# Moving the expert-aggregate evacuation to ScalarE, giving the weight transposes their own PSUM bank, and sharing the last tiles' work with VectorE

A Trainium2 kernel in raw Bass, reviewed for correctness before it was run.

## The reference

~~~python
import numpy as np
import jax
import jax.numpy as jnp
def _softmax(x, axis=-1):
    return jax.nn.softmax(x, axis=axis)
def _gelu(x):
    return jax.nn.gelu(x, approximate=True)
def _silu(x):
    return jax.nn.silu(x)
def _sigmoid(x):
    return jax.nn.sigmoid(x)
def _layernorm(x, axis=-1, eps=1e-05):
    m = jnp.mean(x, axis=axis, keepdims=True)
    v = jnp.var(x, axis=axis, keepdims=True)
    return (x - m) / jnp.sqrt(v + eps)
def _scatter_add(tgt, idx, src, axis=0):
    return tgt.at[idx].add(src)
def _segment_sum(src, seg, n):
    return jax.ops.segment_sum(src, seg, n)
kernel_name = 'mk_adaln_ffn_d1_seqx_r8_603a12'
def setup_inputs(seed: int=0):
    np.random.seed(seed)
    _w = jnp.asarray
    def _rec_inputs():
        import jax
        import jax.numpy as jnp
        _rk = jax.random.key(seed)
        x = -0.000125 + 0.9999 * jax.random.normal(jax.random.fold_in(_rk, 1), (128, 32, 512), jnp.float32)
        _lenS = 32 - jax.random.randint(jax.random.fold_in(_rk, 7), (128,), 0, max(1, 32 // 4) + 1, jnp.int32)
        _lenS2 = 32 - jax.random.randint(jax.random.fold_in(_rk, 8), (128,), 0, max(1, 32 // 4) + 1, jnp.int32)
        cond_128 = 0.0061147 + 1.02565 * jax.random.normal(jax.random.fold_in(_rk, 11), (128, 128), jnp.float32)
        return (x, cond_128)
    x, cond_128 = _rec_inputs()
    def _L0_cond_setup():
        import jax, jax.numpy as jnp
        import numpy as np
        K = 8
        T = 1.0
        D_EMBD = 128
        IN_C = 32
        OUT_C = 32
        BS = 32
        H = 512
        HID = 128
        key = jax.random.key(seed)
        ks = jax.random.split(key, 10)
        s = lambda fan_in: 1.0 / np.sqrt(fan_in)
        return {'x': jax.random.normal(ks[0], (BS, IN_C, H), dtype=jnp.float32), 'embedding': jax.random.normal(ks[1], (BS, D_EMBD), dtype=jnp.float32), 'W0': jax.random.normal(ks[2], (D_EMBD, HID), dtype=jnp.float32) * s(D_EMBD), 'b0': jnp.zeros((HID,), dtype=jnp.float32), 'W1': jax.random.normal(ks[3], (HID, HID), dtype=jnp.float32) * s(HID), 'b1': jnp.zeros((HID,), dtype=jnp.float32), 'W2': jax.random.normal(ks[4], (HID, K), dtype=jnp.float32) * s(HID), 'b2': jnp.zeros((K,), dtype=jnp.float32), 'weight': jax.random.normal(ks[5], (K, OUT_C, IN_C, 1), dtype=jnp.float32) * s(IN_C), 'bias_k': jax.random.normal(ks[6], (K, OUT_C), dtype=jnp.float32) * 0.1}
    _L0_cond_all = _L0_cond_setup()
    _L0_cond_in = {k: v for k, v in _L0_cond_all.items() if k in ('W0', 'b0', 'W1', 'b1', 'W2', 'b2', 'weight', 'bias_k')}
    del _L0_cond_all
    def _L0_ffn_setup():
        import jax, jax.numpy as jnp
        import numpy as np
        S_BITS = 3
        E_BITS = 4
        GROUP = 32
        HID = 512
        FFN = 1376
        B, S = (4, 256)
        def mx_qdq(x, s_bits=S_BITS, e_bits=E_BITS, group=GROUP):
            bias = 2 ** (e_bits - 1) - 1
            shp = x.shape
            xg = x.reshape(*shp[:-1], shp[-1] // group, group)
            tiny = jnp.float32(1e-30)
            amax = jnp.max(jnp.abs(xg), axis=-1, keepdims=True)
            shared_exp = jnp.floor(jnp.log2(jnp.maximum(amax, tiny))) - bias
            scale = jnp.exp2(shared_exp)
            xs = xg / scale
            p = jnp.clip(jnp.floor(jnp.log2(jnp.maximum(jnp.abs(xs), tiny))), 1 - bias, bias)
            step = jnp.exp2(p - s_bits)
            q = jnp.round(xs / step) * step
            maxval = jnp.exp2(jnp.float32(bias)) * (2.0 - 2.0 ** (-s_bits))
            q = jnp.clip(q, -maxval, maxval)
            dq = (q * scale).reshape(shp)
            return x + jax.lax.stop_gradient(dq - x)
        def mx_linear(x, w):
            return jnp.einsum('bsh,oh->bso', mx_qdq(x), mx_qdq(w))
        key = jax.random.key(seed)
        k1, k2, k3, k4 = jax.random.split(key, 4)
        return {'x': jax.random.normal(k1, (B, S, HID), dtype=jnp.float32), 'w_gate': jax.random.normal(k2, (FFN, HID), dtype=jnp.float32) * 0.02, 'w_up': jax.random.normal(k3, (FFN, HID), dtype=jnp.float32) * 0.02, 'w_down': jax.random.normal(k4, (HID, FFN), dtype=jnp.float32) * 0.02}
    _L0_ffn_all = _L0_ffn_setup()
    _L0_ffn_in = {k: v for k, v in _L0_ffn_all.items() if k in ('w_gate', 'w_up', 'w_down')}
    del _L0_ffn_all
    return {'x': x, 'cond_128': cond_128, 'L0_cond_W0': _L0_cond_in['W0'], 'L0_cond_b0': _L0_cond_in['b0'], 'L0_cond_W1': _L0_cond_in['W1'], 'L0_cond_b1': _L0_cond_in['b1'], 'L0_cond_W2': _L0_cond_in['W2'], 'L0_cond_b2': _L0_cond_in['b2'], 'L0_cond_weight': _L0_cond_in['weight'], 'L0_cond_bias_k': _L0_cond_in['bias_k'], 'L0_ffn_w_gate': _L0_ffn_in['w_gate'], 'L0_ffn_w_up': _L0_ffn_in['w_up'], 'L0_ffn_w_down': _L0_ffn_in['w_down']}
def reference(x, cond_128, L0_cond_W0, L0_cond_b0, L0_cond_W1, L0_cond_b1, L0_cond_W2, L0_cond_b2, L0_cond_weight, L0_cond_bias_k, L0_ffn_w_gate, L0_ffn_w_up, L0_ffn_w_down):
    import jax
    import jax.numpy as jnp
    def _L0_cond_ref(x, embedding, W0, b0, W1, b1, W2, b2, weight, bias_k):
        import jax, jax.numpy as jnp
        import numpy as np
        K = 8
        T = 1.0
        D_EMBD = 128
        IN_C = 32
        OUT_C = 32
        BS = 32
        H = 512
        HID = 128
        h = jax.nn.gelu(embedding @ W0 + b0, approximate=False)
        h = jax.nn.gelu(h @ W1 + b1, approximate=False)
        att = jax.nn.softmax((h @ W2 + b2) / T, axis=-1)
        agg_w = jnp.einsum('bk,koi->boi', att, weight[..., 0])
        agg_b = att @ bias_k
        out = jnp.einsum('boi,bih->boh', agg_w, x) + agg_b[:, :, None]
        return out
    def _L0_ffn_ref(x, w_gate, w_up, w_down):
        import jax, jax.numpy as jnp
        import numpy as np
        S_BITS = 3
        E_BITS = 4
        GROUP = 32
        HID = 512
        FFN = 1376
        B, S = (4, 256)
        def mx_qdq(x, s_bits=S_BITS, e_bits=E_BITS, group=GROUP):
            bias = 2 ** (e_bits - 1) - 1
            shp = x.shape
            xg = x.reshape(*shp[:-1], shp[-1] // group, group)
            tiny = jnp.float32(1e-30)
            amax = jnp.max(jnp.abs(xg), axis=-1, keepdims=True)
            shared_exp = jnp.floor(jnp.log2(jnp.maximum(amax, tiny))) - bias
            scale = jnp.exp2(shared_exp)
            xs = xg / scale
            p = jnp.clip(jnp.floor(jnp.log2(jnp.maximum(jnp.abs(xs), tiny))), 1 - bias, bias)
            step = jnp.exp2(p - s_bits)
            q = jnp.round(xs / step) * step
            maxval = jnp.exp2(jnp.float32(bias)) * (2.0 - 2.0 ** (-s_bits))
            q = jnp.clip(q, -maxval, maxval)
            dq = (q * scale).reshape(shp)
            return x + jax.lax.stop_gradient(dq - x)
        def mx_linear(x, w):
            return jnp.einsum('bsh,oh->bso', mx_qdq(x), mx_qdq(w))
        g = mx_linear(x, w_gate)
        u = mx_linear(x, w_up)
        return mx_linear(jax.nn.silu(g) * u, w_down)
    x = x + _L0_ffn_ref(_L0_cond_ref(x, cond_128, L0_cond_W0, L0_cond_b0, L0_cond_W1, L0_cond_b1, L0_cond_W2, L0_cond_b2, L0_cond_weight, L0_cond_bias_k), L0_ffn_w_gate, L0_ffn_w_up, L0_ffn_w_down)
    return x
_drawn_inputs = setup_inputs
def setup_inputs(seed=0):
    import zlib
    import numpy as np
    out = dict(_drawn_inputs(seed))
    spreads = {'L0_cond_b0': (0.0, 0.8), 'L0_cond_b1': (0.0, 0.8), 'L0_cond_b2': (0.0, 0.8)}
    factors = {'cond_128': 8.0,
     'L0_cond_W0': 8.0,
     'L0_cond_W1': 8.0,
     'L0_cond_W2': 8.0,
     'L0_cond_weight': 4.733,
     'L0_cond_bias_k': 8.0,
     'L0_ffn_w_gate': 4.815,
     'L0_ffn_w_up': 4.639,
     'L0_ffn_w_down': 4.638}
    for name, (base, spread) in spreads.items():
        noise = np.random.default_rng([zlib.crc32(name.encode()), seed]).standard_normal(out[name].shape)
        drawn = base * np.exp(spread * noise) if base else spread * noise
        out[name] = jnp.asarray(drawn.astype(out[name].dtype))
    for name, factor in factors.items():
        out[name] = (out[name] * factor).astype(out[name].dtype)
    return out
~~~

## The kernel before

This version passed the check below.

~~~python
import concourse.bass as bass
from concourse import mybir
from contextlib import ExitStack
P = 128
GROUP = 32
B, C, D = 128, 32, 512
BT = P // C
TILES = B // BT
K = 8
OQ = P // (BT * K)
F = 1376
FG = F // GROUP
SLICES = [16, 16, 11]
OFF = [0, 512, 1024]
DG = D // GROUP
DC = D // P
FC = (F + P - 1) // P
FP = FC * P
ROWS = (F + P - 1) // P
LAST = F - (ROWS - 1) * P
EXP16 = 0x7F80
MIN16 = 27 << 7
BIAS16 = 7 << 7
QMAX = 240.0
def adaln_mx_ffn(nc, x, cond, W0, b0, W1, b1, W2, b2, cw, cb, wg, wu, wd, out):
    f32, bf16, f8 = mybir.dt.float32, mybir.dt.bfloat16, mybir.dt.float8e4
    i32, i16 = mybir.dt.int32, mybir.dt.int16
    ALU, ACT, AX = mybir.AluOpType, mybir.ActivationFunctionType, mybir.AxisListType
    x_rows = x.rearrange("(t b) c d -> (b c) t d", b=BT)
    out_rows = out.rearrange("(t b) c d -> (b c) t d", b=BT)
    with ExitStack() as ctx:
        def sb(name, shape, dt):
            return ctx.enter_context(nc.sbuf_tensor(name, shape, dt))
        def pb(name, shape, dt):
            return ctx.enter_context(nc.psum_tensor(name, shape, dt))
        def sem(name):
            return ctx.enter_context(nc.semaphore(name))
        X = sb("X", [P, TILES * D], f32)
        wgT = sb("wgT", [P, DC, F], bf16)
        wuT = sb("wuT", [P, DC, F], bf16)
        wdT = sb("wdT", [P, FC, D], bf16)
        RING = 6
        wnat = sb("wnat", [P, RING, 2, D], f32)
        dnat = sb("dnat", [P, DC, F], f32)
        wq8 = sb("wq8", [P, F], f8)
        wq16 = sb("wq16", [P, F], bf16)
        wd16 = sb("wd16", [P, 2, FP], bf16)
        wmax = sb("wmax", [P, FG], f32)
        wexp = sb("wexp", [P, FG], i16)
        wsc = sb("wsc", [P, 3, FG], bf16)
        winv = sb("winv", [P, FG], f32)
        identf = sb("identf", [P, P], f32)
        ident = sb("ident", [P, P], bf16)
        bdmask = sb("bdmask", [P, BT, C], f32)
        pick_t = sb("pick_t", [P, TILES], f32)
        pick_b = sb("pick_b", [P, BT], f32)
        condn = sb("condn", [P, P], f32)
        condT = sb("condT", [P, P], f32)
        w0s = sb("w0s", [P, P], f32)
        w1s = sb("w1s", [P, P], f32)
        w2s = sb("w2s", [P, K], f32)
        b0c = sb("b0c", [P, 1], f32)
        b1c = sb("b1c", [P, 1], f32)
        b2r = sb("b2r", [P, K], f32)
        h0T = sb("h0T", [P, P], f32)
        h1T = sb("h1T", [P, P], f32)
        logit = sb("logit", [P, K], f32)
        lmax = sb("lmax", [P, 1], f32)
        eatt = sb("eatt", [P, K], f32)
        esum = sb("esum", [P, 1], f32)
        erec = sb("erec", [P, 1], f32)
        att = sb("att", [P, K], f32)
        attm = sb("attm", [P, OQ, BT, K], f32)
        attR = sb("attR", [P, OQ, TILES], f32)
        cwbd = sb("cwbd", [P, C // OQ, P], f32)
        cbbd = sb("cbbd", [BT * K, P], f32)
        aggT = sb("aggT", [P, TILES, C], f32)
        abias = sb("abias", [P, TILES], f32)
        bd = sb("bd", [P, BT, C], f32)
        c32 = sb("c32", [P, D], f32)
        xmax = sb("xmax", [P, DG], f32)
        xexp = sb("xexp", [P, DG], i16)
        xsc = sb("xsc", [P, DG], bf16)
        xinv = sb("xinv", [P, DG], f32)
        xq8 = sb("xq8", [P, D], f8)
        xq16 = sb("xq16", [P, D], bf16)
        xd16 = sb("xd16", [P, D], bf16)
        xT = sb("xT", [P, 2, DC, P], bf16)
        h32 = sb("h32", [P, 2, F], f32)
        hmax = sb("hmax", [P, FG], f32)
        hexp = sb("hexp", [P, FG], i16)
        hsc = sb("hsc", [P, 2, FG], bf16)
        hinv = sb("hinv", [P, FG], f32)
        hq8 = sb("hq8", [P, F], f8)
        hq16 = sb("hq16", [P, F], bf16)
        hd16 = sb("hd16", [P, FP], bf16)
        hT = sb("hT", [P, 2, FC, P], bf16)
        yo = sb("yo", [P, 2, D], f32)
        G = [pb(f"G{n}", [P, 512], f32) for n in range(2)]
        U = [pb(f"U{n}", [P, 512], f32) for n in range(2)]
        Y = pb("Y", [P, 512], f32)
        CP = pb("CP", [P, 512], f32)
        TA = pb("TA", [P, 1024], bf16)
        GB = G[0][:, :].bitcast(bf16)
        AGG, AGG_AT = 2, 5
        x_first, x_second, x_rest = sem("x_first"), sem("x_second"), sem("x_rest")
        cond_in, cwb_in = sem("cond_in"), sem("cwb_in")
        mlp_in = [sem(f"mlp_in{n}") for n in range(3)]
        w_in = [sem(f"w_in{n}") for n in range(RING)]
        d_in = [sem(f"d_in{n}") for n in range(4)]
        pool_c = sem("pool_c")
        logit_r = sem("logit_r")
        dve_c = sem("dve_c")
        act_c = sem("act_c")
        pe_c = sem("pe_c")
        wmax_r, wexp_r, wsc_r, winv_r = sem("wmax_r"), sem("wexp_r"), sem("wsc_r"), sem("winv_r")
        wa_r, wconv_r, wclamp_r, wq_r, wt_r, wt_out = (sem(n) for n in (
            "wa_r", "wconv_r", "wclamp_r", "wq_r", "wt_r", "wt_out"))
        wdt_r = [sem(f"wdt_r{n}") for n in range(2)]
        gu_r = sem("gu_r")
        silu_r = sem("silu_r")
        mul_r = sem("mul_r")
        hmax_r = sem("hmax_r")
        hexp_r, hsc_r, hinv_r = sem("hexp_r"), sem("hsc_r"), sem("hinv_r")
        ha_r = sem("ha_r")
        hconv_r, hclamp_r = sem("hconv_r"), sem("hclamp_r")
        hq_r = sem("hq_r")
        ht_r = sem("ht_r")
        y_r, y_out, yo_r = sem("y_r"), sem("y_out"), sem("yo_r")
        bd_r, c_r, c_out = sem("bd_r"), sem("c_r"), sem("c_out")
        xmax_r, xexp_r, xsc_r, xinv_r = sem("xmax_r"), sem("xexp_r"), sem("xsc_r"), sem("xinv_r")
        xa_r, xconv_r, xclamp_r, xq_r = sem("xa_r"), sem("xconv_r"), sem("xclamp_r"), sem("xq_r")
        xt_r = sem("xt_r")
        hclamp_go, xclamp_go, hconv_go, xconv_go, sp_go = (sem(n) for n in (
            "hclamp_go", "xclamp_go", "hconv_go", "xconv_go", "sp_go"))
        stored = [sem(f"stored{n}") for n in range(2)]
        block = ctx.enter_context(nc.Block())
        def gj(ap, g):
            return ap.rearrange("p (g j) -> p g j", g=g)
        def jg(ap, g):
            return ap.rearrange("p (j g) -> p g j", g=g)
        def per_group(ap, g):
            return ap.unsqueeze(2).broadcast_to([P, g, GROUP])
        def wide(ap):
            return ap[:, 0:1024].rearrange("p (s j g) -> p s j g", s=2, g=16)
        def wide_scale(ap):
            return ap[:, 0:32].rearrange("p (s g) -> p s g", s=2).unsqueeze(2).broadcast_to([P, 2, GROUP, 16])
        def tail(ap):
            return ap[:, 1024:F].rearrange("p (j g) -> p j g", g=SLICES[2])
        def tail_scale(ap):
            return ap[:, 32:FG].unsqueeze(1).broadcast_to([P, GROUP, SLICES[2]])
        def wide_groups(ap):
            return ap[:, 0:1024].rearrange("p (s j g) -> p s g j", s=2, g=16)
        def wide_natural(ap):
            return ap[:, 0:1024].rearrange("p (s g j) -> p s g j", s=2, g=16)
        def upper(ap):
            return ap.bitcast(i16).rearrange("p (n two) -> p n two", two=2)[:, :, 1]
        def pairs(n):
            return n + max(0, n - ROWS)
        class At:
            def __init__(self, base, reg=None):
                self.base, self.reg, self.par = base, reg, base % 2
            def lin(self, k, c):
                v = k * self.base + c
                return v if self.reg is None else self.reg * (2 * k) + v
            def has(self, d):
                return self.reg is not None or 0 <= self.base + d < TILES
        def wait(eng, s, at, k, c):
            if at.reg is not None or k * at.base + c > 0:
                eng.wait_ge(s, at.lin(k, c))
        def pass_waits(eng, s):
            eng.sem_inc(s, 1)
        START = (0, 1, 2, "logits", 3, "softmax", 4, "spread", 5, 6, 7, "aggregate", At(-3), 8)
        MIDDLE = START + (9, At(-2), 10, At(-1), 11, 12)
        SP_ORDER = MIDDLE + ("x 4", "x 8", "x 12", "x 16", 13, 14, "x 20", At(0), 15, "x 24", At(1), 16, At(2), "x 28")
        PE_ORDER = MIDDLE + (At(0), At(1), At(2))
        ACT_ORDER = MIDDLE + ("convert 12", "silu 0", "convert 13", At(0), "convert 14", At(1), At(2))
        POOL_ORDER = MIDDLE + (13, 14, At(0), At(1), At(2))
        DVE_ORDER = START + (9, At(-2), 10, "round -2", At(-1), 11, "round -1", 12, 13, 14, At(0), 15, At(1), 16,
                             At(2))
        def prologue(weights, events, step, order):
            events["mlp"]()
            for item in order:
                if isinstance(item, str) and item in events:
                    events[item]()
                elif isinstance(item, int):
                    weights(item)
                elif isinstance(item, At):
                    step(item)
        nothing = {name: lambda: None for name in ("mlp", "logits", "softmax", "spread", "aggregate")}
        def run(eng, step):
            step(At(3))
            with eng.Fori(0, (TILES - 8) // 2) as r:
                for u in range(2):
                    step(At(4 + u, r))
            for i in range(TILES - 4, TILES + 3):
                step(At(i))
        def scales(dve, mx, ex, sc, inv, mx_r, mx_n, ex_r, sc_r, inv_r, used_r, used_n, at, k):
            def exponent():
                wait(dve, mx_r, at, *mx_n)
                dve.tensor_scalar(ex, upper(mx), EXP16, None, ALU.bitwise_and).then_inc(ex_r, 1)
            def scale():
                wait(dve, ex_r, at, 1, k)
                dve.tensor_scalar(sc.bitcast(i16), ex, float(MIN16), float(-BIAS16), ALU.max, ALU.add).then_inc(sc_r, 1)
            def inverse():
                wait(dve, sc_r, at, 1, k)
                wait(dve, used_r, at, *used_n)
                dve.tensor_scalar(inv.bitcast(i32), sc.bitcast(i16), -65536.0, float(254 << 23),
                                  ALU.mult, ALU.add).then_inc(inv_r, 1)
            return exponent, scale, inverse
        @block.sync
        def _(sp):
            def load_rows(r):
                n = P if r < ROWS - 1 else LAST
                if r >= RING:
                    sp.wait_ge(wclamp_r, r - RING + 1)
                for m, w in enumerate((wg, wu)):
                    sp.dma_start(wnat[0:n, r % RING, m, :], w[r * P:r * P + n, :]).then_inc(w_in[r % RING], 16)
            def load_experts(bl):
                for q in range(OQ):
                    r = (q * BT + bl) * K
                    sp.dma_start(cwbd[r:r + K, :, C * bl:C * bl + C],
                                 cw[:, q * C // OQ:(q + 1) * C // OQ, :]).then_inc(cwb_in, 16)
                sp.dma_start(cbbd[K * bl:K * bl + K, C * bl:C * bl + C], cb).then_inc(cwb_in, 16)
            load_rows(0)
            sp.dma_start(w1s[:, :], W1).then_inc(mlp_in[1], 16)
            sp.dma_start(b1c[:, :], b1.rearrange("(p a) -> p a", a=1)).then_inc(mlp_in[1], 16)
            load_rows(1)
            sp.dma_start(w2s[:, :], W2).then_inc(mlp_in[2], 16)
            sp.dma_start(b2r[:, :], b2.rearrange("(a k) -> a k", a=1).broadcast_to([P, K])).then_inc(mlp_in[2], 16)
            for r in range(2, RING):
                load_rows(r)
            sp.wait_ge(pool_c, 8)
            for bl in range(BT):
                load_experts(bl)
                if bl == BT - 2:
                    load_rows(RING)
            sp.dma_start(X[:, 0:4 * D].rearrange("p (t d) -> p t d", d=D), x_rows[:, 0:4, :]).then_inc(x_first, 16)
            for r in range(RING + 1, ROWS):
                load_rows(r)
            for n in range(DC):
                sp.dma_start(dnat[:, n, :], wd[n * P:(n + 1) * P, :]).then_inc(d_in[n], 16)
            def load_x(n):
                sp.dma_start(X[:, n * D:(n + 4) * D].rearrange("p (t d) -> p t d", d=D),
                             x_rows[:, n:n + 4, :]).then_inc(x_second if n == 4 else x_rest, 16)
            def weights(n):
                if n - 2 >= ROWS:
                    sp.wait_ge(wq_r, pairs(n - 1))
                    c = (n - 2 - ROWS) * P
                    sp.dma_start_transpose(wdT[:, :, c:c + P], wd16[:, n % 2, :]).then_inc(wdt_r[n % 2], 16)
            def step(at):
                if at.has(1):
                    slot = (at.par + 1) % 2
                    wait(sp, xq_r, at, 1, 2)
                    pass_waits(sp, sp_go)
                    wait(sp, gu_r, at, 3, 0)
                    pass_waits(sp, sp_go)
                    sp.dma_start_transpose(xT[:, slot, :, :], xd16[:, :]).then_inc(xt_r, 16)
                if at.has(-1):
                    slot = (at.par + 1) % 2
                    if at.base == 1:
                        sp.wait_ge(pool_c, 14)
                    wait(sp, hq_r, at, 2, 0)
                    pass_waits(sp, sp_go)
                    wait(sp, y_r, at, 1, -2)
                    pass_waits(sp, sp_go)
                    sp.dma_start_transpose(hT[:, slot, :, :], hd16[:, :]).then_inc(ht_r, 16)
                if at.has(-3):
                    wait(sp, yo_r, at, 1, -2)
                    slot = (at.par + 1) % 2
                    sp.dma_start(out_rows[:, bass.ds(at.lin(1, -3), 1), :],
                                 yo[:, slot:slot + 1, :]).then_inc(stored[slot], 16)
            prologue(weights, {**nothing, **{f"x {n}": (lambda n=n: load_x(n)) for n in range(4, TILES, 4)}}, step,
                     SP_ORDER)
            run(sp, step)
            for n in range(2):
                sp.wait_ge(stored[n], 16 * (TILES // 2 + 1))
        @block.gpsimd
        def _(pool):
            pool.memset(wd16[:, :, F:FP], 0.0).then_inc(pool_c, 1)
            pool.memset(identf[:, :], 0.0).then_inc(pool_c, 1)
            pool.memset(ident[:, :], 0.0).then_inc(pool_c, 1)
            pool.wait_ge(pool_c, 3)
            pool.affine_select(out=identf[:, :], in_=identf[:, :], compare_op=ALU.not_equal, fill=1.0,
                               base=0, pattern=[[-1, P]], channel_multiplier=1).then_inc(pool_c, 1)
            pool.affine_select(out=ident[:, :], in_=ident[:, :], compare_op=ALU.not_equal, fill=1.0,
                               base=0, pattern=[[-1, P]], channel_multiplier=1).then_inc(pool_c, 1)
            pool.memset(cwbd[:, :, :], 0.0).then_inc(pool_c, 1)
            pool.memset(attR[:, :, :], 0.0).then_inc(pool_c, 1)
            pool.memset(cbbd[:, :], 0.0).then_inc(pool_c, 1)
            pool.memset(bdmask[:, :, :], 0.0).then_inc(pool_c, 1)
            pool.wait_ge(pool_c, 9)
            for bl in range(BT):
                pool.memset(bdmask[C * bl:C * bl + C, bl, :], 1.0).then_inc(pool_c, 1)
                pool.wait_ge(pool_c, 10 + bl)
            pool.memset(hd16[:, F:FP], 0.0).then_inc(pool_c, 1)
            def weights(n):
                if n >= ROWS + 4:
                    return
                pool.wait_ge(winv_r, n + 1)
                if n < ROWS:
                    v, g = wnat[:, n % RING, :, :].rearrange("p m (g j) -> p (m g) j", j=GROUP), 2 * DG
                else:
                    v, g = gj(dnat[:, n - ROWS, :], FG), FG
                pool.tensor_tensor(v, v, per_group(winv[:, 0:g], g), ALU.mult).then_inc(wa_r, 1)
            def step(at):
                if at.has(3):
                    if at.base == -3:
                        pool.wait_ge(dve_c, 11 + OQ)
                        pool.wait_ge(pool_c, 13)
                    wait(pool, c_r, at, 1, 3)
                    pool.tensor_tensor(bd[:, :, :], aggT[:, bass.ds(at.lin(1, 3), 1), :].broadcast_to([P, BT, C]),
                                       bdmask[:, :, :], ALU.mult).then_inc(bd_r, 1)
                if at.has(-1):
                    wait(pool, hinv_r, at, 1, 0)
                    h = h32[:, (at.par + 1) % 2, :]
                    pool.tensor_tensor(wide(h), wide(h), wide_scale(hinv[:, :]), ALU.mult).then_inc(ha_r, 1)
                    pool.tensor_tensor(tail(h), tail(h), tail_scale(hinv[:, :]), ALU.mult).then_inc(ha_r, 1)
                if at.has(2):
                    wait(pool, xinv_r, at, 1, 3)
                    v = gj(c32[:, :], DG)
                    pool.tensor_tensor(v, v, per_group(xinv[:, :], DG), ALU.mult).then_inc(xa_r, 1)
                if at.has(-3):
                    wait(pool, y_out, at, 1, -2)
                    slot = (at.par + 1) % 2
                    pool.tensor_tensor(yo[:, slot, :], yo[:, slot, :], X[:, bass.ds(at.lin(D, -3 * D), D)],
                                       ALU.add).then_inc(yo_r, 1)
            prologue(weights, nothing, step, POOL_ORDER)
            run(pool, step)
        @block.scalar
        def _(act):
            act.dma_start(condn[:, :], cond).then_inc(cond_in, 16)
            act.dma_start(w0s[:, :], W0).then_inc(mlp_in[0], 16)
            act.dma_start(b0c[:, :], b0.rearrange("(p a) -> p a", a=1)).then_inc(mlp_in[0], 16)
            def mlp():
                act.wait_ge(pe_c, 2)
                act.activation(h0T[:, :], Y[:, 0:P], ACT.Gelu, bias=b0c[:, 0:1]).then_inc(act_c, 1)
                act.wait_ge(pe_c, 3)
                act.activation(h1T[:, :], Y[:, 0:P], ACT.Gelu, bias=b1c[:, 0:1]).then_inc(act_c, 1)
            def logits():
                act.wait_ge(dve_c, 5)
                act.activation(eatt[:, :], logit[:, :], ACT.Exp, accum_out=esum[:, 0:1]).then_inc(act_c, 1)
            def convert(n):
                width = 2 * D if n < ROWS else F
                act.wait_ge(wclamp_r, pairs(n + 1))
                if n:
                    act.wait_ge(wq_r, pairs(n))
                act.activation(wq16[:, 0:width], wq8[:, 0:width], ACT.Copy).then_inc(wconv_r, 1)
            def weights(n):
                if n >= 1:
                    convert(n - 1)
                if n >= 2:
                    rows_out(n - 2)
            def rows_out(r):
                s = min(r // 4, 2)
                g, g0 = SLICES[s], 4 * r - OFF[s] // GROUP
                ng = min(4, g - g0)
                for m, (bank, wT) in enumerate(((TA, wgT), (GB, wuT))):
                    act.wait_ge(wt_r, 2 * r + m + 1)
                    dst = wT[:, :, OFF[s]:OFF[s] + g * GROUP].rearrange("p k (j g) -> p k g j", g=g)
                    act.activation(dst[:, :, g0:g0 + ng, :],
                                   bank[:, 0:DC * P].rearrange("p (k g j) -> p k g j", k=DC, g=4)[:, :, 0:ng, :],
                                   ACT.Copy).then_inc(wt_out, 1)
            def silu(at, s):
                wait(act, gu_r, at, 3, s + 1)
                wait(act, hclamp_r, at, 1, -1)
                o, w = OFF[s], SLICES[s] * GROUP
                act.activation(h32[:, at.par, o:o + w], G[(at.par + s) % 2][:, 0:w], ACT.Silu).then_inc(silu_r, 1)
            def step(at):
                if at.has(0) and at.base != 0:
                    silu(at, 0)
                if at.has(-3):
                    wait(act, y_r, at, 1, -2)
                    slot = (at.par + 1) % 2
                    n = 16 * ((at.base - 3) // 2 + 1)
                    act.wait_ge(stored[slot], n if at.reg is None else at.reg * 16 + n)
                    act.activation(yo[:, slot, :], Y[:, :], ACT.Copy).then_inc(y_out, 1)
                if at.has(0):
                    silu(at, 1)
                    silu(at, 2)
                if at.has(-1):
                    wait(act, hclamp_r, at, 1, 0)
                    wait(act, hq_r, at, 2, -2)
                    pass_waits(act, hconv_go)
                    act.activation(hq16[:, :], hq8[:, :], ACT.Copy).then_inc(hconv_r, 1)
                if at.has(3):
                    if at.base == -3:
                        act.wait_ge(dve_c, 11 + OQ)
                    wait(act, c_r, at, 1, 4)
                    wait(act, xclamp_r, at, 1, 3)
                    act.activation(c32[:, :], CP[:, :], ACT.Identity,
                                   bias=abias[:, bass.ds(at.lin(1, 3), 1)]).then_inc(c_out, 1)
                if at.has(2):
                    wait(act, xclamp_r, at, 1, 3)
                    wait(act, xq_r, at, 1, 2)
                    pass_waits(act, xconv_go)
                    act.activation(xq16[:, :], xq8[:, :], ACT.Copy).then_inc(xconv_r, 1)
            prologue(weights, {**nothing, "mlp": mlp, "logits": logits,
                               "convert 12": lambda: convert(12),
                               "silu 0": lambda: silu(At(0), 0), "convert 13": lambda: convert(13), "convert 14": lambda: convert(14)}, step, ACT_ORDER)
            run(act, step)
        @block.vector
        def _(dve):
            for n in range(2):
                dve.sem_inc(stored[n], 16)
            dve.wait_ge(pool_c, 5)
            ib = identf[:, :].rearrange("p (t b) -> p t b", b=BT)
            dve.tensor_reduce(pick_t[:, :], ib, AX.X, ALU.add).then_inc(dve_c, 1)
            dve.tensor_reduce(pick_b[:, :], ib.rearrange("p t b -> p b t"), AX.X, ALU.add).then_inc(dve_c, 1)
            def mlp():
                dve.wait_ge(pe_c, 1)
                dve.tensor_copy(condT[:, :], Y[:, 0:P]).then_inc(dve_c, 1)
            def logits():
                dve.wait_ge(pe_c, 4)
                dve.wait_ge(mlp_in[2], 32)
                dve.tensor_tensor(logit[:, :], Y[:, 0:K], b2r[:, :], ALU.add).then_inc(logit_r, 1)
                dve.wait_ge(logit_r, 1)
                dve.tensor_reduce(lmax[:, :], logit[:, :], AX.X, ALU.max).then_inc(dve_c, 1)
                dve.wait_ge(dve_c, 4)
                dve.tensor_scalar(logit[:, :], logit[:, :], lmax[:, 0:1], None, ALU.subtract).then_inc(dve_c, 1)
            def softmax():
                dve.wait_ge(act_c, 3)
                dve.reciprocal(erec[:, :], esum[:, :]).then_inc(dve_c, 1)
                dve.wait_ge(dve_c, 6)
                dve.tensor_scalar(att[:, :], eatt[:, :], erec[:, 0:1], None, ALU.mult).then_inc(dve_c, 1)
                dve.wait_ge(dve_c, 7)
                dve.tensor_tensor(attm[:, :, :, :].rearrange("p q b k -> p b q k"),
                                  att[:, :].unsqueeze(1).unsqueeze(1).broadcast_to([P, BT, OQ, K]),
                                  pick_b[:, :].unsqueeze(2).unsqueeze(3).broadcast_to([P, BT, OQ, K]),
                                  ALU.mult).then_inc(dve_c, 1)
            def spread():
                dve.wait_ge(pe_c, 5)
                dve.wait_ge(pool_c, 8)
                for q in range(OQ):
                    r = q * BT * K
                    dve.tensor_copy(attR[r:r + BT * K, q, :], Y[r:r + BT * K, 0:TILES]).then_inc(dve_c, 1)
            def aggregate():
                dve.wait_ge(pe_c, 6)
                outs = aggT[:, :, :].rearrange("p t (q o) -> p o q t", q=OQ)
                for n in range(2):
                    dve.tensor_copy(outs[:, 4 * n:4 * n + 4, :, :],
                                    U[n][:, :].rearrange("p (o q t) -> p o q t", q=OQ, t=TILES)).then_inc(dve_c, 1)
                dve.tensor_copy(abias[:, :], Y[:, 0:TILES]).then_inc(dve_c, 1)
            def tile_scales(n):
                down = n - ROWS
                g = 2 * DG if down < 0 else FG
                if down < 0:
                    dve.wait_ge(w_in[n % RING], 32 * (n // RING + 1))
                    src = wnat[:, n % RING, :, :].rearrange("p m (g j) -> p (m g) j", j=GROUP)
                else:
                    dve.wait_ge(d_in[down], 16)
                    src = gj(dnat[:, down, :], FG)
                dve.tensor_reduce(wmax[:, 0:g], src, AX.X, ALU.max, apply_absolute_value=True).then_inc(wmax_r, 1)
                return scales(dve, wmax[:, 0:g], wexp[:, 0:g], wsc[:, n % 3, 0:g], winv[:, 0:g], wmax_r, (1, 1),
                              wexp_r, wsc_r, winv_r, wa_r, (1, 0), At(n), 1)
            def round8(n):
                dve.wait_ge(wa_r, n + 1)
                if n:
                    dve.wait_ge(wconv_r, n)
                src = wnat[:, n % RING, :, :].rearrange("p m d -> p (m d)") if n < ROWS else dnat[:, n - ROWS, :]
                dve.tensor_scalar(wide_groups(wq8[:, :]), wide_natural(src), QMAX, -QMAX, ALU.min, ALU.max,
                                  saturate=False).then_inc(wclamp_r, 1)
                if n >= ROWS:
                    dve.tensor_scalar(jg(wq8[:, 1024:F], SLICES[2]), gj(src[:, 1024:F], SLICES[2]), QMAX, -QMAX, ALU.min, ALU.max,
                                      saturate=False).then_inc(wclamp_r, 1)
            def rescale(n):
                dve.wait_ge(wconv_r, n + 1)
                if n > 1:
                    dve.wait_ge(*((wt_r, 2 * (n - 1)) if n < ROWS + 2 else (wdt_r[n % 2], 16)))
                sc = wsc[:, n % 3, :]
                dve.tensor_tensor(wide(wd16[:, n % 2, :]), wide(wq16[:, :]), wide_scale(sc), ALU.mult).then_inc(wq_r, 1)
                if n >= ROWS:
                    dve.tensor_tensor(tail(wd16[:, n % 2, :]), tail(wq16[:, :]), tail_scale(sc), ALU.mult).then_inc(wq_r, 1)
            def weights(n):
                steps = tile_scales(n) if n < ROWS + 4 else ()
                for k, part in enumerate(steps):
                    part()
                    if k == 0 and n >= 2:
                        rescale(n - 2)
                if n >= ROWS + 4:
                    rescale(n - 2)
                if 1 <= n < ROWS + 5:
                    round8(n - 1)
            def mul(at, s):
                wait(dve, silu_r, at, 3, s + 1)
                o, w = OFF[s], SLICES[s] * GROUP
                dve.tensor_tensor(h32[:, at.par, o:o + w], h32[:, at.par, o:o + w], U[(at.par + s) % 2][:, 0:w],
                                  ALU.mult).then_inc(mul_r, 1)
            def round_x(at):
                wait(dve, xa_r, at, 1, 3)
                wait(dve, xconv_r, at, 1, 2)
                pass_waits(dve, xclamp_go)
                dve.tensor_scalar(jg(xq8[:, :], DG), gj(c32[:, :], DG), QMAX, -QMAX, ALU.min, ALU.max,
                                  saturate=False).then_inc(xclamp_r, 1)
            def step(at):
                h = h32[:, at.par, :]
                if at.has(1):
                    wait(dve, xconv_r, at, 1, 2)
                    wait(dve, xt_r, at, 16, 16)
                    dve.tensor_tensor(xd16[:, :].rearrange("p (j g) -> p j g", g=DG),
                                      xq16[:, :].rearrange("p (j g) -> p j g", g=DG),
                                      xsc[:, :].unsqueeze(1).broadcast_to([P, GROUP, DG]), ALU.mult).then_inc(xq_r, 1)
                if at.has(2):
                    wait(dve, c_out, at, 1, 3)
                    dve.tensor_reduce(xmax[:, :], gj(c32[:, :], DG), AX.X, ALU.max,
                                      apply_absolute_value=True).then_inc(xmax_r, 1)
                if at.has(0):
                    mul(at, 0)
                if at.has(2):
                    for part in scales(dve, xmax[:, :], xexp[:, :], xsc[:, :], xinv[:, :], xmax_r, (1, 3),
                                       xexp_r, xsc_r, xinv_r, xa_r, (1, 2), at, 3):
                        part()
                if at.has(0):
                    mul(at, 1)
                if at.has(-1):
                    wait(dve, ha_r, at, 2, 0)
                    wait(dve, hconv_r, at, 1, -1)
                    pass_waits(dve, hclamp_go)
                    dve.tensor_scalar(hq8[:, :], h32[:, (at.par + 1) % 2, :], QMAX, -QMAX, ALU.min, ALU.max,
                                      saturate=False).then_inc(hclamp_r, 1)
                if at.has(0):
                    wait(dve, mul_r, at, 3, 2)
                    dve.tensor_reduce(hmax[:, 0:32].rearrange("p (s g) -> p s g", s=2), wide_groups(h),
                                      AX.X, ALU.max, apply_absolute_value=True).then_inc(hmax_r, 1)
                    mul(at, 2)
                if at.has(2) and at.base >= 0:
                    round_x(at)
                if at.has(0):
                    wait(dve, mul_r, at, 3, 3)
                    dve.tensor_reduce(hmax[:, 32:FG], jg(h[:, 1024:F], SLICES[2]), AX.X, ALU.max,
                                      apply_absolute_value=True).then_inc(hmax_r, 1)
                if at.has(0):
                    for part in scales(dve, hmax[:, :], hexp[:, :], hsc[:, at.par, :], hinv[:, :], hmax_r, (2, 2),
                                       hexp_r, hsc_r, hinv_r, ha_r, (2, 0), at, 1):
                        part()
                if at.has(-1):
                    wait(dve, hconv_r, at, 1, 0)
                    wait(dve, ht_r, at, 16, -16)
                    sc = hsc[:, (at.par + 1) % 2, :]
                    dve.tensor_tensor(wide(hd16[:, :]), wide(hq16[:, :]), wide_scale(sc), ALU.mult).then_inc(hq_r, 1)
                    dve.tensor_tensor(tail(hd16[:, :]), tail(hq16[:, :]), tail_scale(sc), ALU.mult).then_inc(hq_r, 1)
            prologue(weights, {"mlp": mlp, "logits": logits, "softmax": softmax, "spread": spread,
                               "aggregate": aggregate, "round -2": lambda: round_x(At(-2)),
                           "round -1": lambda: round_x(At(-1))}, step, DVE_ORDER)
            run(dve, step)
        @block.tensor
        def _(pe):
            def mlp():
                pe.wait_ge(cond_in, 16)
                pe.wait_ge(pool_c, 5)
                pe.matmul(Y[:, 0:P], condn[:, :], identf[:, :], start=True, stop=True).then_inc(pe_c, 1)
                pe.wait_ge(dve_c, 3)
                pe.wait_ge(mlp_in[0], 32)
                pe.matmul(Y[:, 0:P], w0s[:, :], condT[:, :], start=True, stop=True).then_inc(pe_c, 1)
                pe.wait_ge(act_c, 1)
                pe.wait_ge(mlp_in[1], 32)
                pe.matmul(Y[:, 0:P], w1s[:, :], h0T[:, :], start=True, stop=True).then_inc(pe_c, 1)
                pe.wait_ge(act_c, 2)
                pe.wait_ge(mlp_in[2], 32)
                pe.matmul(Y[:, 0:K], h1T[:, :], w2s[:, :], start=True, stop=True).then_inc(pe_c, 1)
            def softmax():
                pe.wait_ge(dve_c, 8)
                pe.matmul(Y[:, 0:TILES], attm[:, :, :, :].rearrange("p q b k -> p (q b k)"), pick_t[:, :],
                          start=True, stop=True).then_inc(pe_c, 1)
            def spread():
                pe.wait_ge(dve_c, 8 + OQ)
                pe.wait_ge(cwb_in, 16 * (OQ + 1) * BT)
                pe.matmul(Y[:, 0:TILES], cbbd[:, :], attR[0:BT * K, 0, :], start=True, stop=True)
            def weights(n):
                if AGG_AT <= n < AGG_AT + AGG:
                    for o in range(8 * (n - AGG_AT) // AGG, 8 * (n + 1 - AGG_AT) // AGG):
                        last = pe.matmul(U[o // 4][:, (o % 4) * P:(o % 4 + 1) * P], cwbd[:, o, :],
                                         attR[:, :, :].rearrange("p q t -> p (q t)"), start=True, stop=True)
                    if n == AGG_AT + AGG - 1:
                        last.then_inc(pe_c, 1)
                if n >= 2:
                    transposes(n - 2)
            def transposes(n):
                pe.wait_ge(wq_r, pairs(n + 1))
                for m, bank in enumerate((TA, GB)):
                    if n:
                        pe.wait_ge(wt_out, 2 * n - 1 + m)
                    for k in range(DC):
                        last = pe.transpose(bank[:, k * P:(k + 1) * P], wd16[:, n % 2, m * D + k * P:m * D + (k + 1) * P],
                                            ident[:, :])
                    last.then_inc(wt_r, 1)
            def gate_up(at, s):
                wait(pe, mul_r, at, 3, s - 1)
                if s == 0:
                    wait(pe, xt_r, at, 16, 16)
                w = SLICES[s] * GROUP
                slot = (at.par + s) % 2
                for k in range(DC):
                    for bank, wT in ((G[slot], wgT), (U[slot], wuT)):
                        last = pe.matmul(bank[:, 0:w], xT[:, at.par, k, :], wT[:, k, OFF[s]:OFF[s] + w],
                                         start=(k == 0), stop=(k == DC - 1))
                last.then_inc(gu_r, 1)
            def down(at):
                wait(pe, ht_r, at, 16, -16)
                wait(pe, y_out, at, 1, -2)
                for c in range(FC):
                    n = P if c < FC - 1 else LAST
                    last = pe.matmul(Y[:, :], hT[0:n, at.par, c, :], wdT[0:n, c, :], start=(c == 0),
                                     stop=(c == FC - 1))
                last.then_inc(y_r, 1)
            def step(at):
                if at.base == 0:
                    pe.wait_ge(wt_out, 2 * ROWS)
                if at.has(0):
                    gate_up(at, 0)
                if at.base == 3:
                    for done in wdt_r:
                        pe.wait_ge(done, 16 * DC // 2)
                    pe.wait_ge(dve_c, 11 + OQ)
                    down(At(2))
                if at.has(0):
                    gate_up(at, 1)
                if at.has(3):
                    if at.base == -3:
                        pe.wait_ge(x_first, 16)
                    if at.base == 1:
                        pe.wait_ge(x_second, 16)
                    if at.base == 5:
                        pe.wait_ge(x_rest, 16 * (TILES // 4 - 2))
                    wait(pe, bd_r, at, 1, 4)
                    wait(pe, c_out, at, 1, 3)
                    pe.matmul(CP[:, :], bd[:, :, :].rearrange("p b o -> p (b o)"), X[:, bass.ds(at.lin(D, 3 * D), D)],
                              start=True, stop=True).then_inc(c_r, 1)
                if at.has(0):
                    gate_up(at, 2)
                if at.has(-2) and at.base != 2:
                    down(at)
            prologue(weights, {**nothing, "mlp": mlp, "softmax": softmax, "spread": spread}, step, PE_ORDER)
            run(pe, step)
_INS = ['x', 'cond_128', 'L0_cond_W0', 'L0_cond_b0', 'L0_cond_W1', 'L0_cond_b1', 'L0_cond_W2', 'L0_cond_b2',
        'L0_cond_weight', 'L0_cond_bias_k', 'L0_ffn_w_gate', 'L0_ffn_w_up', 'L0_ffn_w_down']
_OUTS = [((128, 32, 512), 'float32')]
def kernel(**inputs):
    import numpy as _np
    import concourse.bacc as _bacc
    from concourse import mybir as _mybir
    from concourse.bass_utils import run_bass_kernel_spmd as _run
    nc = _bacc.Bacc("TRN2", target_bir_lowering=False, num_devices=1)
    arrays, args = {}, []
    for name in _INS:
        a = _np.ascontiguousarray(inputs[name])
        if name == 'L0_cond_weight':
            a = a.reshape(a.shape[:3])
        arrays[f"in_{name}_dram"] = a
        args.append(nc.dram_tensor(f"in_{name}_dram", a.shape, _mybir.dt.from_np(a.dtype), kind="ExternalInput").ap())
    for i, (shape, dtype) in enumerate(_OUTS):
        dt = _mybir.dt.from_np(_np.dtype(dtype))
        args.append(nc.dram_tensor(f"out_{i}_dram", shape, dt, kind="ExternalOutput").ap())
    adaln_mx_ffn(nc, *args)
    r = _run(nc, [arrays], core_ids=[0])
    return r.results[0]["out_0_dram"]
~~~

## The change

The change relieves the busiest engines at both ends of the kernel. In the prologue, ScalarE instead of VectorE copies the aggregated expert weights and biases out of PSUM, signalled by a new semaphore `agg_r`, and the second transpose target becomes its own bank `TB` rather than a view of `G[0]`. In the drain, VectorE is idle, so it takes the wide part of the last tile's inverse scaling from GpSimd. It also fuses the last output tile's PSUM evacuation and residual add into one instruction.

~~~diff
--- before.py
+++ after.py
@@ -100,9 +100,9 @@
         U = [pb(f"U{n}", [P, 512], f32) for n in range(2)]
         Y = pb("Y", [P, 512], f32)
         CP = pb("CP", [P, 512], f32)
         TA = pb("TA", [P, 1024], bf16)
-        GB = G[0][:, :].bitcast(bf16)
+        TB = pb("TB", [P, 1024], bf16)
         AGG, AGG_AT = 2, 5
         x_first, x_second, x_rest = sem("x_first"), sem("x_second"), sem("x_rest")
         cond_in, cwb_in = sem("cond_in"), sem("cwb_in")
         mlp_in = [sem(f"mlp_in{n}") for n in range(3)]
@@ -111,8 +111,9 @@
         pool_c = sem("pool_c")
         logit_r = sem("logit_r")
         dve_c = sem("dve_c")
         act_c = sem("act_c")
+        agg_r = sem("agg_r")
         pe_c = sem("pe_c")
         wmax_r, wexp_r, wsc_r, winv_r = sem("wmax_r"), sem("wexp_r"), sem("wsc_r"), sem("winv_r")
         wa_r, wconv_r, wclamp_r, wq_r, wt_r, wt_out = (sem(n) for n in (
             "wa_r", "wconv_r", "wclamp_r", "wq_r", "wt_r", "wt_out"))
@@ -305,23 +306,24 @@
                 pool.tensor_tensor(v, v, per_group(winv[:, 0:g], g), ALU.mult).then_inc(wa_r, 1)
             def step(at):
                 if at.has(3):
                     if at.base == -3:
-                        pool.wait_ge(dve_c, 11 + OQ)
+                        pool.wait_ge(agg_r, 3)
                         pool.wait_ge(pool_c, 13)
                     wait(pool, c_r, at, 1, 3)
                     pool.tensor_tensor(bd[:, :, :], aggT[:, bass.ds(at.lin(1, 3), 1), :].broadcast_to([P, BT, C]),
                                        bdmask[:, :, :], ALU.mult).then_inc(bd_r, 1)
                 if at.has(-1):
                     wait(pool, hinv_r, at, 1, 0)
                     h = h32[:, (at.par + 1) % 2, :]
-                    pool.tensor_tensor(wide(h), wide(h), wide_scale(hinv[:, :]), ALU.mult).then_inc(ha_r, 1)
+                    if at.base != TILES:
+                        pool.tensor_tensor(wide(h), wide(h), wide_scale(hinv[:, :]), ALU.mult).then_inc(ha_r, 1)
                     pool.tensor_tensor(tail(h), tail(h), tail_scale(hinv[:, :]), ALU.mult).then_inc(ha_r, 1)
                 if at.has(2):
                     wait(pool, xinv_r, at, 1, 3)
                     v = gj(c32[:, :], DG)
                     pool.tensor_tensor(v, v, per_group(xinv[:, :], DG), ALU.mult).then_inc(xa_r, 1)
-                if at.has(-3):
+                if at.has(-3) and at.base != TILES + 2:
                     wait(pool, y_out, at, 1, -2)
                     slot = (at.par + 1) % 2
                     pool.tensor_tensor(yo[:, slot, :], yo[:, slot, :], X[:, bass.ds(at.lin(D, -3 * D), D)],
                                        ALU.add).then_inc(yo_r, 1)
@@ -339,8 +341,15 @@
                 act.activation(h1T[:, :], Y[:, 0:P], ACT.Gelu, bias=b1c[:, 0:1]).then_inc(act_c, 1)
             def logits():
                 act.wait_ge(dve_c, 5)
                 act.activation(eatt[:, :], logit[:, :], ACT.Exp, accum_out=esum[:, 0:1]).then_inc(act_c, 1)
+            def aggregate():
+                act.wait_ge(pe_c, 6)
+                outs = aggT[:, :, :].rearrange("p t (q o) -> p o q t", q=OQ)
+                for n in range(2):
+                    act.activation(outs[:, 4 * n:4 * n + 4, :, :],
+                                   U[n][:, :].rearrange("p (o q t) -> p o q t", q=OQ, t=TILES), ACT.Copy).then_inc(agg_r, 1)
+                act.activation(abias[:, :], Y[:, 0:TILES], ACT.Copy).then_inc(agg_r, 1)
             def convert(n):
                 width = 2 * D if n < ROWS else F
                 act.wait_ge(wclamp_r, pairs(n + 1))
                 if n:
@@ -354,9 +363,9 @@
             def rows_out(r):
                 s = min(r // 4, 2)
                 g, g0 = SLICES[s], 4 * r - OFF[s] // GROUP
                 ng = min(4, g - g0)
-                for m, (bank, wT) in enumerate(((TA, wgT), (GB, wuT))):
+                for m, (bank, wT) in enumerate(((TA, wgT), (TB, wuT))):
                     act.wait_ge(wt_r, 2 * r + m + 1)
                     dst = wT[:, :, OFF[s]:OFF[s] + g * GROUP].rearrange("p k (j g) -> p k g j", g=g)
                     act.activation(dst[:, :, g0:g0 + ng, :],
                                    bank[:, 0:DC * P].rearrange("p (k g j) -> p k g j", k=DC, g=4)[:, :, 0:ng, :],
@@ -368,9 +377,9 @@
                 act.activation(h32[:, at.par, o:o + w], G[(at.par + s) % 2][:, 0:w], ACT.Silu).then_inc(silu_r, 1)
             def step(at):
                 if at.has(0) and at.base != 0:
                     silu(at, 0)
-                if at.has(-3):
+                if at.has(-3) and at.base != TILES + 2:
                     wait(act, y_r, at, 1, -2)
                     slot = (at.par + 1) % 2
                     n = 16 * ((at.base - 3) // 2 + 1)
                     act.wait_ge(stored[slot], n if at.reg is None else at.reg * 16 + n)
@@ -384,9 +393,9 @@
                     pass_waits(act, hconv_go)
                     act.activation(hq16[:, :], hq8[:, :], ACT.Copy).then_inc(hconv_r, 1)
                 if at.has(3):
                     if at.base == -3:
-                        act.wait_ge(dve_c, 11 + OQ)
+                        act.wait_ge(agg_r, 3)
                     wait(act, c_r, at, 1, 4)
                     wait(act, xclamp_r, at, 1, 3)
                     act.activation(c32[:, :], CP[:, :], ACT.Identity,
                                    bias=abias[:, bass.ds(at.lin(1, 3), 1)]).then_inc(c_out, 1)
@@ -394,9 +403,9 @@
                     wait(act, xclamp_r, at, 1, 3)
                     wait(act, xq_r, at, 1, 2)
                     pass_waits(act, xconv_go)
                     act.activation(xq16[:, :], xq8[:, :], ACT.Copy).then_inc(xconv_r, 1)
-            prologue(weights, {**nothing, "mlp": mlp, "logits": logits,
+            prologue(weights, {**nothing, "mlp": mlp, "logits": logits, "aggregate": aggregate,
                                "convert 12": lambda: convert(12),
                                "silu 0": lambda: silu(At(0), 0), "convert 13": lambda: convert(13), "convert 14": lambda: convert(14)}, step, ACT_ORDER)
             run(act, step)
         @block.vector
@@ -433,15 +442,8 @@
                 dve.wait_ge(pool_c, 8)
                 for q in range(OQ):
                     r = q * BT * K
                     dve.tensor_copy(attR[r:r + BT * K, q, :], Y[r:r + BT * K, 0:TILES]).then_inc(dve_c, 1)
-            def aggregate():
-                dve.wait_ge(pe_c, 6)
-                outs = aggT[:, :, :].rearrange("p t (q o) -> p o q t", q=OQ)
-                for n in range(2):
-                    dve.tensor_copy(outs[:, 4 * n:4 * n + 4, :, :],
-                                    U[n][:, :].rearrange("p (o q t) -> p o q t", q=OQ, t=TILES)).then_inc(dve_c, 1)
-                dve.tensor_copy(abias[:, :], Y[:, 0:TILES]).then_inc(dve_c, 1)
             def tile_scales(n):
                 down = n - ROWS
                 g = 2 * DG if down < 0 else FG
                 if down < 0:
@@ -511,8 +513,18 @@
                                        xexp_r, xsc_r, xinv_r, xa_r, (1, 2), at, 3):
                         part()
                 if at.has(0):
                     mul(at, 1)
+                if at.base == TILES:
+                    dve.wait_ge(hinv_r, TILES)
+                    last = h32[:, (at.par + 1) % 2, :]
+                    dve.tensor_tensor(wide(last), wide(last), wide_scale(hinv[:, :]), ALU.mult).then_inc(ha_r, 1)
+                if at.base == TILES + 2:
+                    slot = (at.par + 1) % 2
+                    dve.wait_ge(y_r, TILES)
+                    dve.wait_ge(stored[slot], 16 * ((at.base - 3) // 2 + 1))
+                    dve.tensor_tensor(yo[:, slot, :], X[:, (TILES - 1) * D:TILES * D], Y[:, :],
+                                      ALU.add).then_inc(yo_r, 1)
                 if at.has(-1):
                     wait(dve, ha_r, at, 2, 0)
                     wait(dve, hconv_r, at, 1, -1)
                     pass_waits(dve, hclamp_go)
@@ -538,10 +550,10 @@
                     wait(dve, ht_r, at, 16, -16)
                     sc = hsc[:, (at.par + 1) % 2, :]
                     dve.tensor_tensor(wide(hd16[:, :]), wide(hq16[:, :]), wide_scale(sc), ALU.mult).then_inc(hq_r, 1)
                     dve.tensor_tensor(tail(hd16[:, :]), tail(hq16[:, :]), tail_scale(sc), ALU.mult).then_inc(hq_r, 1)
-            prologue(weights, {"mlp": mlp, "logits": logits, "softmax": softmax, "spread": spread,
-                               "aggregate": aggregate, "round -2": lambda: round_x(At(-2)),
+            prologue(weights, {**nothing, "mlp": mlp, "logits": logits, "softmax": softmax, "spread": spread,
+                               "round -2": lambda: round_x(At(-2)),
                            "round -1": lambda: round_x(At(-1))}, step, DVE_ORDER)
             run(dve, step)
         @block.tensor
         def _(pe):
@@ -576,9 +588,9 @@
                 if n >= 2:
                     transposes(n - 2)
             def transposes(n):
                 pe.wait_ge(wq_r, pairs(n + 1))
-                for m, bank in enumerate((TA, GB)):
+                for m, bank in enumerate((TA, TB)):
                     if n:
                         pe.wait_ge(wt_out, 2 * n - 1 + m)
                     for k in range(DC):
                         last = pe.transpose(bank[:, k * P:(k + 1) * P], wd16[:, n % 2, m * D + k * P:m * D + (k + 1) * P],
@@ -610,9 +622,9 @@
                     gate_up(at, 0)
                 if at.base == 3:
                     for done in wdt_r:
                         pe.wait_ge(done, 16 * DC // 2)
-                    pe.wait_ge(dve_c, 11 + OQ)
+                    pe.wait_ge(agg_r, 3)
                     down(At(2))
                 if at.has(0):
                     gate_up(at, 1)
                 if at.has(3):
~~~

## The check

The check is the build for the chip, then a run in the instruction-level simulator with its race detector on. The run must end, and the outputs must be finite and agree with the reference within bounds. The ways it can end:

A. it passes
B. a data race: two accesses to the same memory (SBUF, PSUM or DRAM) that nothing orders, a PSUM bank conflict among them
C. a semaphore race: a wait that different increments can meet, or an increment or clear that is not ordered with a wait and can change what the wait sees
D. deadlock or hang: instructions wait on each other for ever, whether the build finds the cycle, the simulator stops, or the run times out
E. NaN or inf turns up in an output or on the way
F. wrong values: finite, but they differ from the reference by more than the check allows
G. a read of memory that was never written or still holds another tile's data, or an access out of bounds
H. the build refuses the kernel: no space, an operand or instruction that the hardware rules do not allow, or a check of the builder such as low-precision accumulation
I. the chip stops the program with an error

## The review, before the run

**PSUM space.** `G` ×2, `U` ×2, `Y`, `CP`, `TA` and `TB` are eight tensors of 2 KiB per partition, which is exactly eight banks. `TB` has the same shape and dtype as `TA`, and its reuse is still gated by `wt_out, 2 * n - 1 + m`. Safe.

**Aggregate on ScalarE.**
- `act.wait_ge(pe_c, 6)` follows the last aggregate matmul in PE's `weights(6)`. The earlier bias matmul into `Y` is covered by PE order.
- ScalarE's preceding `weights(7)` needs `wclamp_r` 7 and `wt_r` 12. Both are produced inside the other engines' `weights(7)`, so there is no cycle.
- `agg_r` receives three increments, all from ScalarE, and every waiter asks for 3.
- The next writes to `U` and `Y` are safe. PE's first `CP` matmul waits `bd_r` 1, and Pool issues that only after `agg_r` 3. That step precedes `At(0)` in `PE_ORDER`.
- No remaining wait needs `dve_c` above 8+OQ = 12, which is still reached.
- VectorE's "aggregate" entry falls to `nothing`.

**`ha_r` with two producers (base 32).**
- Pool does the tail columns 1024:F and VectorE does columns 0:1024. The bytes are disjoint in `h32[:, 1]`.
- VectorE waits `hinv_r` 32 before reading `hinv`.
- The only wait that sees both increments is `wait(dve, ha_r, at, 2, 0)` = 64, and it needs both.
- The wait for 62 passes on VectorE before its own increment. Pool's tail needs `hinv_r` 32, which comes after that wait. The order of the two increments does not matter.

**Last output tile (base 34): data.**
- VectorE waits `y_r` 32.
- It also waits `stored[1]` ≥ 16·(31//2+1) = 256, which is the initial 16 plus the stores of tiles 1, 3, …, 29. Slot 1 is therefore free.
- `y_out` now ends at 31. The largest remaining wait is PE's `down` at base 33, which asks for 31.
- One PSUM input and one SBUF input is legal on VectorE.

**`yo_r` with two producers: least trusted.** Pool makes increments for tiles 0..30 and VectorE makes the one for tile 31. SP waits `yo_r` ≥ 31 at base 33 before storing tile 30 from slot 0, and ≥ 32 at base 34. The wait for 31 is sound only if VectorE's increment must follow Pool's tile-30 increment. The chain behind VectorE's increment is:
- `y_r` 32 comes from PE `down` at base 33.
- That `down` waits `ht_r` 512 (SP at base 32) and `y_out` 31 (ScalarE's copy of tile 30).
- `stored[1]` 256 covers only tile 29, because tile 30 uses slot 0.

None of these passes through Pool's tile-30 addition. ScalarE's `y_out` 31 releases two independent paths. One is Pool's `yo[:, slot, :]` + X with its `yo_r` increment. The other is PE's `down`, then VectorE's add with its `yo_r` increment.

With 30 increments in place, either one can bring `yo_r` to 31. If VectorE's lands first, SP sends `yo[:, 0]` to DRAM without tile 30's residual while Pool is still writing it.

By time, Pool probably wins: one 512-column add against eleven 512-column matmuls plus an add. The values in a normal simulation would then be right. The order is luck, however, and a race detector judges order. The old code kept all 32 `yo_r` increments on Pool, so count and tile always matched. A separate semaphore for the last tile, or a VectorE wait proving that Pool's tile-30 addition is done, would close it.

**Numerics.** A ScalarE Copy of fp32 and a fused fp32 add leave the results unchanged apart from where they are computed. No uninitialised read was found.

Chances: A 17%, B 9%, C 67%, D 2%, E 0.5%, F 1.5%, G 1%, H 1.5%, I 0.5%.

Forecast: C

## The result

The version failed with a semaphore race.

~~~text
SemaphoreRace: DVE (I-1572) increments semaphore 150:yo_r from 31 to 32 and is not ordered after SP (I-277)'s wait for it >= 31, which can be met by Pool (I-472) (incremented it to 31) and also by this update: on hardware the wait may pass after either.
~~~

## The repair

A later version passed the same check. Against the failing version:

~~~diff
--- before.py
+++ after.py
@@ -127,7 +127,7 @@
         hconv_r, hclamp_r = sem("hconv_r"), sem("hclamp_r")
         hq_r = sem("hq_r")
         ht_r = sem("ht_r")
-        y_r, y_out, yo_r = sem("y_r"), sem("y_out"), sem("yo_r")
+        y_r, y_out, yo_r, last_sum = sem("y_r"), sem("y_out"), sem("yo_r"), sem("last_sum")
         bd_r, c_r, c_out = sem("bd_r"), sem("c_r"), sem("c_out")
         xmax_r, xexp_r, xsc_r, xinv_r = sem("xmax_r"), sem("xexp_r"), sem("xsc_r"), sem("xinv_r")
         xa_r, xconv_r, xclamp_r, xq_r = sem("xa_r"), sem("xconv_r"), sem("xclamp_r"), sem("xq_r")
@@ -267,7 +267,10 @@
                     pass_waits(sp, sp_go)
                     sp.dma_start_transpose(hT[:, slot, :, :], hd16[:, :]).then_inc(ht_r, 16)
                 if at.has(-3):
-                    wait(sp, yo_r, at, 1, -2)
+                    if at.base == TILES + 2:
+                        sp.wait_ge(last_sum, 1)
+                    else:
+                        wait(sp, yo_r, at, 1, -2)
                     slot = (at.par + 1) % 2
                     sp.dma_start(out_rows[:, bass.ds(at.lin(1, -3), 1), :],
                                  yo[:, slot:slot + 1, :]).then_inc(stored[slot], 16)
@@ -523,7 +526,7 @@
                     dve.wait_ge(y_r, TILES)
                     dve.wait_ge(stored[slot], 16 * ((at.base - 3) // 2 + 1))
                     dve.tensor_tensor(yo[:, slot, :], X[:, (TILES - 1) * D:TILES * D], Y[:, :],
-                                      ALU.add).then_inc(yo_r, 1)
+                                      ALU.add).then_inc(last_sum, 1)
                 if at.has(-1):
                     wait(dve, ha_r, at, 2, 0)
                     wait(dve, hconv_r, at, 1, -1)
~~~

## Which parts matter

Each of these was run through the same check:

- only the part of the repair at lines 130 to 130 (from `y_r, y_out, yo_r = sem("y_r"), sem("y_out"), sem("yo_r")`) of the failing version: failed with a semaphore race, as before
- the repair without its part at lines 270 to 270 (from `wait(sp, yo_r, at, 1, -2)`) of the failing version: deadlocked ("DeadlockException: Deadlock detected! / simulate(): machine quiescent with 5 timeline(s) still parked — deadlock: /   core 0 I-2225: parked on SemWait { wait: SyncWait { sync_type: semaphore, id: 97, ant_name: Some("barrier_Pool_Activation_PE_DVE_SP_release"), wait_mode: sem_ge_imm, wait_value: Some(1), wait_reg: None }, receive_overhead_ns: 4 }")
- the repair without its part at lines 526 to 526 (from `ALU.add).then_inc(yo_r, 1)`) of the failing version: failed with a semaphore race, as before

## Why

**The lines that cause it.** The change gave `yo_r` a second producer. Pool's addition is now guarded by `if at.has(-3) and at.base != TILES + 2:`. It therefore runs for bases 3 to 33 and makes 31 increments, for tiles 0 to 30. At base 34 VectorE runs `dve.tensor_tensor(yo[:, slot, :], X[:, (TILES - 1) * D:TILES * D], Y[:, :],` and ends with `ALU.add).then_inc(yo_r, 1)`. SP kept one counting rule for all tiles, `wait(sp, yo_r, at, 1, -2)`. That rule asks for 31 at base 33 (store of tile 30, slot 0) and for 32 at base 34 (store of tile 31, slot 1).

**How the message comes about.** The wait for 31 means "tile 30 is summed" only if VectorE's increment cannot be among the first 31. Two waits stand directly before VectorE's addition; its earlier waits belong to base 32 or before, ahead of Pool's addition of tile 30.
- `dve.wait_ge(y_r, TILES)` needs the last `down` on PE, at base 33. That matmul group waits for `y_out` 31 and `ht_r` 512. ScalarE's copy of tile 30 makes the first, and SP's transpose at base 32 makes the second.
- `dve.wait_ge(stored[slot], 16 * ((at.base - 3) // 2 + 1))` asks for 256 on slot 1. The initial 16 plus 15 stores of the odd tiles 1 to 29 give that. The last of these stores is issued at SP's base 32.

Neither chain reaches Pool's addition of tile 30, nor SP's wait at base 33. `y_out` 31 releases Pool and PE independently, so Pool's last increment and VectorE's increment are unordered. In the simulated run Pool came first. The tool says it "incremented it to 31" and that VectorE then went "from 31 to 32". The fault reported is the missing order, not a wrong count.

**The repair.** It has three places.
- `last_sum` is declared. This part alone failed with the same race, because nothing used the semaphore.
- VectorE increments `last_sum` instead of `yo_r`. Without this part the race stays as before.
- SP waits for `last_sum` at base 34. Without this part the run deadlocks. In code order, SP's last store waits for `yo_r` 32, while the only producer left, Pool, has made its 31st and last increment at base 33. The tool's line names an instruction, I-2225, parked on a barrier semaphore. That SP is the one stuck on `yo_r` follows from the count and is not printed.

The two uses are needed together, and the declaration supplies their name. This cures the fault rather than hiding it. All 31 increments of `yo_r` are again Pool's, so 31 implies tile 30. `last_sum` has one producer and directly orders the write of slot 1 before its store.

**Unrelated lines.** `TB`, `agg_r`, the move of the aggregate copies and the split of the last inverse scaling stay in the passing version. `ha_r` also has two producers at the end, but its only wait that both can meet asks for 64, which needs every increment.

**Not settled.** No run shows VectorE's increment landing first, nor what the output would then hold.

## On a chip

It could do harm on a chip: if VectorE's increment landed before Pool's tile-30 addition, SP could store `yo[:, 0]` without its residual, or half updated, and nothing in the kernel would report it. The Trainium skill's page "Trainium Architecture — The Big Picture" says that the engines run in parallel and synchronise only through semaphores, and no semaphore in the code orders these two. Pool came first in the simulation, and the matmuls of the last `down` make the bad order look unlikely; how often it would occur is not shown.

## The review in hindsight

The review named the fault and the letter. The step that decided it was to take the wait for 31, ask which increments could meet it, and walk VectorE's chain back. It ended in "None of these passes through Pool's tile-30 addition." It also noted that `stored[1]` 256 covers only tile 29, which closes a path that might have supplied an order. Its guess that "Pool probably wins" agrees with the tool, which saw Pool make the 31st increment.

One point is left open. The review offered two cures: "A separate semaphore for the last tile, or a VectorE wait proving that Pool's tile-30 addition is done, would close it." Only the first is shown to pass. The tool's complaint is that the increment "is not ordered after SP (I-277)'s wait". A VectorE wait on Pool's tile-30 addition would make 31 imply tile 30 again, by count. It would put the increment after Pool's but not after SP's wait, so whether the checker would accept it is open (not run).

## What to carry to other kernels

When the last trip of a loop is moved to another engine, look at every counting semaphore that the trip used to increment. A count need not identify a particular item once the order of its increments is not fixed, so for each intermediate wait ask whether the new producer could supply the increment that meets it. A wait for the full total from all producers does not have this weakness. Giving the moved trip its own semaphore passed the check in this kernel. Check that the increment and the wait move together: here the increment moved without its wait deadlocked, and the wait moved without its increment left the race.
